# A change to a kernel

A Trainium2 kernel in Tile for eight cores. Each change is traced through the code before it is run; then its result is given, and at the end why.

## The inputs

From the reference program:

~~~python
kernel_name = 'mk_adj_resnorm_d2_adj_r2_43287d'
~~~

The reference program's inputs, by name, type and shape, before any split over the cores:

~~~text
x: bfloat16 [64, 128, 256]
adj: bfloat16 [128, 128]
L0_gnn_Wq: bfloat16 [256, 256]
L0_gnn_Wk: bfloat16 [256, 256]
L0_gnn_Wv: bfloat16 [256, 256]
L1_gnn_w_qkv: bfloat16 [256, 768]
L1_gnn_w_proj: bfloat16 [256, 256]
L1_gnn_b_proj: bfloat16 [256]
L1_gnn_ln_gamma: bfloat16 [256]
L1_gnn_ln_beta: bfloat16 [256]
~~~

## The kernel

This version passes the check below.

~~~python
import numpy as np
import ml_dtypes
from concourse import bass, libnrt, mybir
F32 = mybir.dt.float32
BF = mybir.dt.bfloat16
ALU = mybir.AluOpType
ACTF = mybir.ActivationFunctionType
NB = 8
NP = 4
D = 256
H = 8
HD = 32
EPS = 1e-5
NEG = -1e30
PE, ACT, DVE, POOL = "PE", "ACT", "DVE", "POOL"
COL = 0.5
SLACK = 0.15
OFFS = (0.0,3.0,6.0,9.0)
SHOW = True
POOLB = (2, 2, 2, 0)
SAFE = 3600.0 * HD / (D * D)
GOFF = 8.0
SPLIT = (False, False, False, True)
def input_shard_spec():
    return {"x": (("core_a", "core_b", "hbm"), None, None)}
class Op:
    __slots__ = ("name", "engs", "fn", "deps", "alloc", "uses", "off", "idx", "tail", "prio")
class Sched:
    def __init__(self, latency, slack):
        self.ops, self.by, self.avail = [], {}, {}
        self.latency, self.slack = latency, slack
    def ready_at(self, name, t):
        self.avail[name] = t
    def op(self, name, engs, fn, deps=(), alloc=(), uses=(), off=0.0):
        o = Op()
        o.name, o.fn, o.deps, o.alloc, o.uses, o.off = name, fn, list(deps), list(alloc), list(uses), off
        o.engs = engs if isinstance(engs, list) else [engs]
        o.idx = len(self.ops)
        self.ops.append(o)
        assert name not in self.by, name
        self.by[name] = o
    def run(self):
        readers, after = {}, {}
        for o in self.ops:
            for b in o.alloc + o.uses:
                readers[b] = readers.get(b, 0) + 1
            for d in o.deps:
                after.setdefault(d, []).append(o)
        def tail(o):
            if getattr(o, "tail", None) is None:
                o.tail = max([tail(a) for a in after.get(o.name, [])], default=0.0) + o.engs[0][1] + self.latency[o.engs[0][0]]
            return o.tail
        for o in self.ops:
            o.tail = None
        for o in self.ops:
            o.prio = o.off - tail(o)
        fin, fin_eng = dict(self.avail), {}
        eng_t = {PE: 0.0, ACT: 0.0, DVE: 0.0, POOL: 0.0}
        banks = [(0.0, k) for k in range(8)]
        held, last = {}, {}
        pending = list(self.ops)
        order = []
        while pending:
            cands = []
            for o in pending:
                if any(d not in fin for d in o.deps) or len(banks) < len(o.alloc):
                    continue
                tb = max([b[0] for b in sorted(banks)[: len(o.alloc)]], default=0.0)
                best = None
                for eng, cost in o.engs:
                    t = max(eng_t[eng], tb)
                    for d in o.deps:
                        fe = fin_eng.get(d)
                        t = max(t, fin[d] + (0.06 if fe == eng else self.latency[fe]))
                    if best is None or t + cost < best[2]:
                        best = (eng, t, t + cost)
                cands.append((o, *best))
            assert cands, "no op can start: " + ", ".join(o.name for o in pending[:8])
            first = min(c[2] for c in cands) + self.slack
            o, eng, t, end = min((c for c in cands if c[2] <= first), key=lambda c: (c[0].prio, c[0].idx))
            pending.remove(o)
            eng_t[eng] = end
            fin[o.name], fin_eng[o.name] = end, eng
            banks.sort()
            for b in o.alloc:
                held[b] = banks.pop(0)[1]
            got = {b: held[b] for b in o.alloc + o.uses}
            for b in o.alloc + o.uses:
                last[b] = max(last.get(b, 0.0), end + self.latency[eng])
                readers[b] -= 1
                if readers[b] == 0:
                    banks.append((last[b], held[b]))
            order.append((t, end, eng, o, got))
        order.sort(key=lambda r: (r[0], r[3].idx))
        self.spans = {}
        for t, end, eng, o, got in order:
            for b in got:
                lo, hi, k = self.spans.get(b, (t, end, got[b]))
                self.spans[b] = (min(lo, t), max(hi, last[b]), k)
        return order
    def fill(self, order, make, cost):
        pe = [r for r in order if r[2] == PE]
        extra = []
        for a, b in zip(pe, pe[1:]):
            n = int((b[0] - a[1] - 0.25) * 0.75 / cost)
            lo, hi = a[1], b[0]
            if n < 1:
                continue
            busy = {k for l, h, k in self.spans.values() if l - 0.3 < hi and h + 0.3 > lo}
            free = [k for k in range(8) if k not in busy]
            if not free:
                continue
            o = Op()
            o.name, o.alloc, o.idx, o.fn = f"fill{len(extra)}", [f"fill{len(extra)}"], -1, None
            o.fn = make(o.name, n)
            extra.append((a[1] + 0.01, a[1] + n * cost, PE, o, {o.name: free[0]}))
        order += extra
        order.sort(key=lambda r: (r[0], r[3].idx))
def kernel(tc, ins, outs):
    nc = tc.nc
    out = outs[0]
    consts = np.concatenate([np.eye(128), np.kron(np.eye(4), np.ones((HD, HD)))], axis=1)
    const_d = nc.inline_tensor(consts.astype(np.float32).astype(ml_dtypes.bfloat16), name="consts")
    with (
        tc.sbuf_pool(name="cst", bufs=1) as cst,
        tc.psum_pool(name="ps", bufs=1) as pp,
    ):
        x_sb = [cst.tile([128, 2, D], BF, name=f"x_sb{p}") for p in range(NP)]
        xv = ins["x"].rearrange("b n d -> n b d")
        cst_sb = cst.tile([128, 2, 128], BF, name="cst_sb")
        ident, bdiag = cst_sb[:, 0, :], cst_sb[:, 1, :]
        wq = cst.tile([128, 2, D], BF, name="wq")
        wk_ = cst.tile([128, 2, D], BF, name="wk_")
        wv = cst.tile([128, 2, D], BF, name="wv")
        wqkv = cst.tile([128, 2, 3 * D], BF, name="wqkv")
        wpr = cst.tile([128, 2, D], BF, name="wpr")
        adj = cst.tile([128, 128], BF, name="adj_sb")
        gam = cst.tile([128, D], BF, name="gam")
        betar = cst.tile([1, D], BF, name="betar")
        brow = cst.tile([1, D], BF, name="brow")
        nc.sync.dma_start(out=wq[:], in_=ins["L0_gnn_Wq"].rearrange("(t p) d -> p t d", p=128))
        nc.scalar.dma_start(out=wk_[:], in_=ins["L0_gnn_Wk"].rearrange("(t p) d -> p t d", p=128))
        nc.sync.dma_start(out=x_sb[0][:], in_=xv[:, 0:2, :])
        nc.scalar.dma_start(out=cst_sb[:].rearrange("p a b -> p (a b)"), in_=const_d[:, :])
        nc.sync.dma_start(out=x_sb[1][:], in_=xv[:, 2:4, :])
        nc.scalar.dma_start(out=wv[:], in_=ins["L0_gnn_Wv"].rearrange("(t p) d -> p t d", p=128))
        nc.sync.dma_start(out=adj[:], in_=ins["adj"][:, :])
        nc.scalar.dma_start(out=wqkv[:], in_=ins["L1_gnn_w_qkv"].rearrange("(t p) d -> p t d", p=128))
        nc.sync.dma_start(out=x_sb[2][:], in_=xv[:, 4:6, :])
        nc.sync.dma_start(out=wpr[:], in_=ins["L1_gnn_w_proj"].rearrange("(t p) d -> p t d", p=128))
        nc.sync.dma_start(out=brow[:], in_=ins["L1_gnn_b_proj"][:].unsqueeze(0))
        nc.sync.dma_start(out=gam[:], in_=ins["L1_gnn_ln_gamma"][:].unsqueeze(0).broadcast_to([128, D]))
        nc.sync.dma_start(out=betar[:], in_=ins["L1_gnn_ln_beta"][:].unsqueeze(0))
        nc.sync.dma_start(out=x_sb[3][:], in_=xv[:, 6:8, :])
        neghalf = cst.tile([128, 2], F32, name="neghalf")
        ones_row = cst.tile([1, 128], BF, name="ones_row")
        ones_col = cst.tile([128, 1], BF, name="ones_col")
        warm = cst.tile([128, 512], BF, name="warm")
        nc.vector.memset(warm[:], 0.0)
        nc.vector.memset(neghalf[:], -0.5)
        nc.vector.memset(ones_row[:], 1.0)
        nc.vector.memset(ones_col[:], 1.0)
        navg = cst.tile([128, 128], BF, name="navg")
        nc.vector.memset(navg[:], -1.0 / D)
        cmat = cst.tile([128, 128], BF, name="cmat")
        v1 = [cst.tile([128, 2, H, 33], BF, name=f"v1_{p}") for p in range(NP)]
        for p in range(NP):
            nc.gpsimd.memset(v1[p][:, :, :, 32:33], 1.0)
        bt = cst.tile([128, 2, D], BF, name="bt")
        wvt = cst.tile([128, 2, D], BF, name="wvt")
        mb = cst.tile([128, 128], BF, name="mb")
        wcc = cst.tile([128, 2, D], BF, name="wcc")
        wc = cst.tile([128, 2, 3, D], BF, name="wc")
        bcc = cst.tile([1, 2, D], BF, name="bcc")
        rs = cst.tile([128, 2], F32, name="rs")
        rb = cst.tile([1, 1], F32, name="rb")
        jw = cst.tile([128, D], BF, name="jw")
        outc = [cst.tile([128, 2, D], BF, name=f"outc{p}") for p in range(NP)]
        lat = {PE: 0.2, ACT: 0.2, DVE: 0.15, POOL: 0.1, None: 0.0}
        S = Sched(lat, SLACK)
        for name, t in dict(wq=3.0, wk=3.2, x0=3.4, ident=3.7, x1=4.0, wv=4.4, adj=4.7, wqkv=6.0, x2=6.4, wpr=6.8, brow=7.0, gam=7.2, beta=7.4, x3=7.6).items():
            S.ready_at(name, t)
        P = {}
        tiles = {}
        def sb(name, shape, dt=BF):
            if name not in tiles:
                tiles[name] = cst.tile(shape, dt, name=name)
            return tiles[name]
        def f32b(b):
            return P[b]
        def copy(eng, o, i):
            if eng == ACT:
                nc.scalar.copy(o, i)
            else:
                nc.vector.tensor_copy(o, i)
        def cols(n, k=1):
            return n * COL / 1000 + 0.02 * k
        CP32 = [(ACT, 0.478), (DVE, 0.598)]
        CP16 = [(DVE, 0.331), (ACT, 0.478)]
        def f_warm(e):
            for _ in range(8):
                nc.tensor.matmul(P["w"][:], lhsT=warm[:, 0:128], rhs=warm[:], start=True, stop=True)
        S.op("warm", (PE, 2.9), f_warm, alloc=["w"])
        def f_bt(e):
            for dt_ in range(2):
                for t in range(2):
                    nc.tensor.matmul(P["bt"][:, dt_ * 256:(dt_ + 1) * 256], lhsT=wq[:, t, dt_ * 128:(dt_ + 1) * 128], rhs=wk_[:, t, :], start=(t == 0), stop=(t == 1))
        S.op("bt", (PE, cols(1024)), f_bt, deps=["wq", "wk"], alloc=["bt"])
        S.op("btc", (ACT, 0.478), lambda e: copy(e, bt[:].rearrange("p t d -> p (t d)"), P["bt"][:]), deps=["bt"], uses=["bt"])
        def f_wvt(e):
            pst = P["wvt"].bitcast16()
            for t in range(2):
                for dt_ in range(2):
                    nc.tensor.transpose(pst[:, dt_ * 256 + t * 128: dt_ * 256 + (t + 1) * 128], wv[:, t, dt_ * 128:(dt_ + 1) * 128], ident)
        S.op("wvt", (PE, cols(512)), f_wvt, deps=["wv", "ident"], alloc=["wvt"])
        S.op("wvtc", CP16, lambda e: copy(e, wvt[:].rearrange("p t d -> p (t d)"), P["wvt"].bitcast16()[:]), deps=["wvt"], uses=["wvt"])
        adjt = cst.tile([128, 128], BF, name="adjt")
        def f_adj(e):
            nc.tensor.transpose(P["adj"].bitcast16()[:, 0:128], adj[:], ident)
        S.op("adjt", (PE, cols(128)), f_adj, deps=["adj", "ident"], alloc=["adj"])
        S.op("mb", (DVE, 0.131), lambda e: nc.vector.tensor_scalar(mb[:], P["adj"].bitcast16()[:, 0:128], 0.0, NEG, op0=ALU.is_equal, op1=ALU.mult), deps=["adjt"], uses=["adj"])
        gabs = cst.tile([128, 4, 128], BF, name="gabs")
        gjunk = cst.tile([128, 128], BF, name="gjunk")
        grow = cst.tile([128, 4], F32, name="grow")
        growb = cst.tile([128, 4], BF, name="growb")
        gmax = cst.tile([1, 2], F32, name="gmax")
        gprod = cst.tile([1, 1], F32, name="gprod")
        safe = cst.tile([1, 1], mybir.dt.int32, name="safe")
        def f_gram(e):
            for w in range(2):
                for et in range(2):
                    for t in range(2):
                        blk = wqkv[:, t, w * D + et * 128: w * D + (et + 1) * 128]
                        nc.tensor.matmul(P["gram"][:, (w * 2 + et) * 128:(w * 2 + et + 1) * 128], lhsT=blk, rhs=blk, start=(t == 0), stop=(t == 1))
        def f_grow(e):
            nc.vector.tensor_tensor(gabs[:], P["gram"][:].rearrange("p (k c) -> p k c", k=4), bdiag.unsqueeze(1).broadcast_to([128, 4, 128]), op=ALU.mult)
            for k in range(4):
                nc.vector.scalar_tensor_tensor(gjunk[:], gabs[:, k, :], -1.0, gabs[:, k, :], op0=ALU.mult, op1=ALU.max, accum_out=grow[:, k:k + 1])
            nc.vector.tensor_copy(growb[:], grow[:])
        def f_grt(e):
            for k in range(4):
                nc.tensor.matmul(P["grt"][0:1, k * 128:(k + 1) * 128], lhsT=growb[:, k:k + 1], rhs=ident, start=True, stop=True)
        def f_safe(e):
            nc.vector.tensor_reduce(gmax[:], P["grt"][0:1, :].rearrange("p (w c) -> p w c", w=2), axis=mybir.AxisListType.X, op=ALU.max)
            nc.vector.tensor_tensor(gprod[:], gmax[:, 0:1], gmax[:, 1:2], op=ALU.mult)
            nc.vector.tensor_scalar(safe[:], gprod[:], SAFE, None, op0=ALU.is_le)
        S.op("gram", (PE, cols(1024)), f_gram, deps=["wqkv"], alloc=["gram"], off=GOFF)
        S.op("grow", (DVE, 1.5), f_grow, deps=["gram"], uses=["gram"], off=GOFF)
        S.op("grt", (PE, cols(512)), f_grt, deps=["grow"], alloc=["grt"], off=GOFF)
        S.op("safe", (DVE, 0.5), f_safe, deps=["grt"], uses=["grt"], off=GOFF)
        S.op("cmat", (DVE, 0.1), lambda e: nc.vector.tensor_scalar(cmat[:], ident, -1.0 / D, None, op0=ALU.add), deps=["ident"])
        S.op("adjc", (DVE, 0.131), lambda e: nc.vector.tensor_copy(adjt[:], P["adj"].bitcast16()[:, 0:128]), deps=["adjt"], uses=["adj"])
        def f_ctr(w):
            def f(e):
                for t in range(2):
                    for u in range(2):
                        nc.tensor.matmul(P[f"ctr{w}"][:, t * D:(t + 1) * D], lhsT=(cmat if u == t else navg)[:], rhs=wqkv[:, u, w * D:(w + 1) * D], start=(u == 0), stop=(u == 1))
            return f
        def f_rs(e):
            for t in range(2):
                nc.scalar.activation(jw[:], wpr[:, t, :], ACTF.Copy, scale=1.0 / D, accum_out=rs[:, t:t + 1])
            nc.scalar.activation(jw[0:1, :], brow[:], ACTF.Copy, scale=1.0 / D, accum_out=rb[:])
        def f_wcc(e):
            for t in range(2):
                nc.vector.tensor_scalar(wcc[:, t, :], wpr[:, t, :], rs[:, t:t + 1], None, op0=ALU.subtract)
            for i in range(2):
                nc.vector.tensor_scalar(bcc[:, i, :], brow[:], rb[:], None, op0=ALU.subtract)
        S.op("rs", (ACT, 1.2), f_rs, deps=["wpr", "brow"])
        S.op("wcc", (DVE, 0.8), f_wcc, deps=["rs"])
        for w in range(3):
            S.op(f"ctr{w}", (PE, cols(1024)), f_ctr(w), deps=["wqkv", "cmat"], alloc=[f"ctr{w}"])
            S.op(f"ctrc{w}", CP32, (lambda w: lambda e: copy(e, wc[:, :, w, :], P[f"ctr{w}"][:].rearrange("p (t d) -> p t d", t=2)))(w), deps=[f"ctr{w}"], uses=[f"ctr{w}"])
        def transposes(dst, src):
            for t in range(2):
                for i in range(2):
                    nc.tensor.transpose(dst[:, (t * 2 + i) * 128:(t * 2 + i + 1) * 128], src[:, i, t * 128:(t + 1) * 128], ident)
        keep = {}
        def pair(p):
            base = OFFS[p]
            split = SPLIT[p]
            n = lambda s: f"{s}{p}"
            def op(name, engs, fn, deps=(), alloc=(), uses=()):
                S.op(n(name), engs, fn, deps=[d[1:] if d[0] == "=" else n(d) for d in deps], alloc=[n(a) for a in alloc], uses=[n(u) for u in uses], off=base)
            keep[p] = {}
            xT = sb(n("xT"), [128, 2, 2, 128])
            zT = sb(n("zT"), [128, 2, 2, 128])
            v0 = sb(n("v0"), [128, 2, D])
            rT = sb(n("rT"), [128, 2, 128])
            rT2 = sb(n("rT2"), [128, 2, 128])
            nsq = sb(n("nsq"), [128, 2], F32)
            rn = sb(n("rn"), [128, 2], F32)
            y0 = sb(n("y0"), [128, 2, D])
            mv = sb(n("mv"), [128, 2, 2], F32)
            st = sb(n("st"), [128, 2, 6], F32)
            ve = sb(n("ve"), [128, 2], F32)
            r0 = sb(n("r0"), [128, 2], F32)
            dg = sb(n("dg"), [128, 2, 128])
            x1T = sb(n("x1T"), [128, 2, 2, 128])
            qT = sb(n("qT"), [128, 2, 2, 128])
            kT = sb(n("kT"), [128, 2, 2, 128])
            pexp = [sb(n(f"pexp{j}_"), [128, 4, 128]) for j in range(4)]
            rc = sb(n("rc"), [128, 2, H], F32)
            on = sb(n("on"), [128, 2, H, 32])
            oT = sb(n("oT"), [128, 2, 2, 128])
            ss = sb(n("ss"), [128, 2], F32)
            junk = sb(n("junk"), [128, 2, D])
            ve1 = sb(n("ve1"), [128, 2], F32)
            r1 = sb(n("r1"), [128, 2], F32)
            tt = sb(n("tt"), [128, 2, D])
            st2 = sb(n("st2"), [128, 2, 6], F32)
            mv2 = sb(n("mv2"), [128, 2, 2], F32)
            ve2 = sb(n("ve2"), [128, 2], F32)
            r2 = sb(n("r2"), [128, 2], F32)
            nm = sb(n("nm"), [128, 2], F32)
            keep[p].update(qT=qT, kT=kT, pexp=pexp)
            fl = lambda t4: t4[:].rearrange("p t b n -> p (t b n)")
            PB = lambda k: P[n(k)]
            op("xt", (PE, cols(512)), lambda e: transposes(PB("bx").bitcast16(), x_sb[p]), deps=[f"=x{p}", "=ident"], alloc=["bx"])
            op("xtc", CP16, lambda e: copy(e, fl(xT), PB("bx").bitcast16()[:]), deps=["xt"], uses=["bx"])
            def f_z(e):
                pz = PB("bz")[:].rearrange("p (t c) -> p t c", t=2)
                for dt_ in range(2):
                    for t in range(2):
                        nc.tensor.matmul(pz[:, dt_, :], lhsT=bt[:, t, dt_ * 128:(dt_ + 1) * 128], rhs=xT[:, t, :, :].rearrange("p b n -> p (b n)"), start=(t == 0), stop=(t == 1))
            op("z", (PE, cols(1024)), f_z, deps=["xtc", "=btc"], alloc=["bz"])
            op("zc", CP32, lambda e: copy(e, fl(zT), PB("bz")[:]), deps=["z"], uses=["bz"])
            def f_v(e):
                pv = PB("bv")[:].rearrange("p (t c) -> p t c", t=2)
                for i in range(2):
                    for t in range(2):
                        nc.tensor.matmul(pv[:, i, :], lhsT=xT[:, t, i, :], rhs=wvt[:, t, :], start=(t == 0), stop=(t == 1))
            op("v", (PE, cols(1024)), f_v, deps=["xtc", "=wvtc"], alloc=["bv"])
            op("vc", CP32, lambda e: copy(e, v0[:].rearrange("p b d -> p (b d)"), PB("bv")[:]), deps=["v"], uses=["bv"])
            def f_r(e):
                for i in range(2):
                    for t in range(2):
                        nc.tensor.matmul(PB("br")[:, i * 128:(i + 1) * 128], lhsT=xT[:, t, i, :], rhs=zT[:, t, i, :], start=(t == 0), stop=(t == 1))
            op("r", (PE, cols(512)), f_r, deps=["zc"], alloc=["br"])
            op("rm", (DVE, 0.335), lambda e: nc.vector.tensor_tensor(rT[:], PB("br")[:, 0:256].rearrange("p (b n) -> p b n", b=2), adj[:].unsqueeze(1).broadcast_to([128, 2, 128]), op=ALU.mult), deps=["r", "=adj"], uses=["br"])
            op("rsq", (POOL, 0.63), lambda e: nc.gpsimd.tensor_tensor(rT2[:], rT[:], rT[:], op=ALU.mult), deps=["rm"])
            def f_n(e):
                for i in range(2):
                    nc.tensor.matmul(PB("br")[:, 256 + i:257 + i], lhsT=rT2[:, i, :], rhs=ones_col[:], start=True, stop=True)
            op("n", (PE, 0.06), f_n, deps=["rsq"], uses=["br"])
            op("nc", (DVE, 0.067), lambda e: nc.vector.tensor_copy(nsq[:], PB("br")[:, 256:258]), deps=["n"], uses=["br"])
            op("rn", (POOL, 0.67), lambda e: nc.gpsimd.tensor_tensor(rn[:], nsq[:], neghalf[:], op=ALU.pow), deps=["nc"])
            def f_o(e):
                for i in range(2):
                    nc.tensor.matmul(PB("bo")[:, i * D:(i + 1) * D], lhsT=rT[:, i, :], rhs=v0[:, i, :], start=True, stop=True)
            op("o", (PE, cols(512)), f_o, deps=["rm", "vc"], alloc=["bo"])
            def f_y(i):
                return lambda e: nc.vector.scalar_tensor_tensor(y0[:, i, :], PB("bo")[:, i * D:(i + 1) * D], rn[:, i:i + 1], x_sb[p][:, i, :], op0=ALU.mult, op1=ALU.add)
            def f_b(e):
                for i in range(2):
                    nc.vector.bn_stats(st[:, i, :], y0[:, i, :])
                for i in range(2):
                    nc.vector.bn_aggr(mv[:, i, :], st[:, i, :])
            for i in range(2):
                op(f"y{i}_", (DVE, 0.396), f_y(i), deps=["o", "rn"], uses=["bo"])
            op("b", (DVE, 0.85), f_b, deps=["y0_", "y1_"])
            def f_ve(e):
                nc.gpsimd.tensor_scalar(ve[:], mv[:, :, 1], 1.0, EPS, op0=ALU.mult, op1=ALU.add)
                nc.gpsimd.tensor_tensor(r0[:], ve[:], neghalf[:], op=ALU.pow)
            op("ve", (POOL, 0.93), f_ve, deps=["b"])
            def f_dg(e):
                for i in range(2):
                    nc.vector.tensor_scalar(dg[:, i, :], ident, r0[:, i:i + 1], None, op0=ALU.mult)
            op("dg", (DVE, 0.33), f_dg, deps=["ve"])
            def f_xt1(e):
                for t in range(2):
                    for i in range(2):
                        nc.tensor.matmul(PB("by")[:, (t * 2 + i) * 128:(t * 2 + i + 1) * 128], lhsT=y0[:, i, t * 128:(t + 1) * 128], rhs=dg[:, i, :], start=True, stop=True)
            op("xt1", (PE, cols(512)), f_xt1, deps=["dg"], alloc=["by"])
            op("xt1c", CP32, lambda e: copy(e, fl(x1T), PB("by")[:]), deps=["xt1"], uses=["by"])
            def f_qk(w, bank):
                def f(e):
                    pq = PB(bank)[:].rearrange("p (t c) -> p t c", t=2)
                    for et in range(2):
                        for t in range(2):
                            nc.tensor.matmul(pq[:, et, :], lhsT=wc[:, t, w, et * 128:(et + 1) * 128], rhs=x1T[:, t, :, :].rearrange("p b n -> p (b n)"), start=(t == 0), stop=(t == 1))
                return f
            op("q", (PE, cols(1024)), f_qk(0, "bq"), deps=["xt1c", "=ctrc0"], alloc=["bq"])
            op("k", (PE, cols(1024)), f_qk(1, "bk"), deps=["xt1c", "=ctrc1"], alloc=["bk"])
            op("qc", CP32, lambda e: copy(e, fl(qT), PB("bq")[:]), deps=["q"], uses=["bq"])
            op("kc", CP32, lambda e: copy(e, fl(kT), PB("bk")[:]), deps=["k"], uses=["bk"])
            def f_v1(e):
                for i in range(2):
                    for t in range(2):
                        nc.tensor.matmul(PB("bv1")[:, i * D:(i + 1) * D], lhsT=x1T[:, t, i, :], rhs=wc[:, t, 2, :], start=(t == 0), stop=(t == 1))
            op("v1", (PE, cols(1024)), f_v1, deps=["xt1c", "=ctrc2"], alloc=["bv1"])
            op("v1c", CP32, lambda e: copy(e, v1[p][:, :, :, 0:32], PB("bv1")[:].rearrange("p (b h d) -> p b h d", b=2, h=H)), deps=["v1"], uses=["bv1"])
            def f_sc(e):
                for j in range(4 - POOLB[p]):
                    nc.tensor.matmul(PB(f"bs{j}_")[:].rearrange("p (c n) -> p c n", c=4), lhsT=ident, rhs=mb[:].unsqueeze(1).broadcast_to([128, 4, 128]), start=True, stop=False)
                for t in range(2):
                    for i in range(2):
                        for j in range(4):
                            c = (t * 2 + i) * 128
                            nc.tensor.matmul(PB(f"bs{j}_")[:, c:c + 128], lhsT=kT[32 * j:32 * j + 32, t, i, :], rhs=qT[32 * j:32 * j + 32, t, i, :], start=(j >= 4 - POOLB[p]), stop=(j >= 4 - POOLB[p] or (t == 1 and i == 1)))
            op("sc", (PE, cols(512 * (4 - POOLB[p])) + 0.4), f_sc, deps=["qc", "kc", "=mb"], alloc=[f"bs{j}_" for j in range(4)])
            def f_e(j, i):
                def f(e):
                    src = PB(f"bs{j}_")[:].rearrange("p (t b n) -> p t b n", t=2, b=2)
                    dst = pexp[j][:].rearrange("p (t b) n -> p t b n", t=2)
                    if i is None:
                        nc.scalar.activation(dst, src, ACTF.Exp, scale=HD ** -0.5)
                    else:
                        nc.scalar.activation(dst[:, :, i, :], src[:, :, i, :], ACTF.Exp, scale=HD ** -0.5)
                return f
            halves = (0, 1) if split else (None,)
            for i in halves:
                for j in (3, 2, 1, 0):
                    op(f"e{j}{'' if i is None else i}_", (ACT, 0.478 if i is None else 0.264), f_e(j, i), deps=["sc"], uses=[f"bs{j}_"])
            ev_ = {}
            for j in range(4):
                ev_[j] = "e"
                if j >= 4 - POOLB[p]:
                    assert not split
                    ev_[j] = "em"
                    op(f"em{j}_", (POOL, 1.11), lambda e, j=j: nc.gpsimd.tensor_tensor(pexp[j][:], pexp[j][:], adjt[:].unsqueeze(1).broadcast_to([128, 4, 128]), op=ALU.mult), deps=[f"e{j}_", "=adjc"])
            def f_av(i):
                def f(e):
                    for h in range(H):
                        nc.tensor.matmul(PB(f"ba{i}_")[:, h * 33:(h + 1) * 33], lhsT=pexp[h % 4][:, (h // 4) * 2 + i, :], rhs=v1[p][:, i, h, :], start=True, stop=True)
                return f
            def f_on(i):
                def f(e):
                    pa = PB(f"ba{i}_")[:, 0:264].rearrange("p (h c) -> p h c", h=H)
                    nc.vector.reciprocal(rc[:, i, :].unsqueeze(2), pa[:, :, 32:33])
                    nc.vector.tensor_tensor(on[:, i, :, :], pa[:, :, 0:32], rc[:, i, :].unsqueeze(2).broadcast_to([128, H, 32]), op=ALU.mult)
                return f
            for i in range(2):
                op(f"av{i}_", (PE, 0.24), f_av(i), deps=[f"{ev_[j]}{j}{i if split else ''}_" for j in range(4)] + ["v1c"], alloc=[f"ba{i}_"])
                op(f"on{i}_", (DVE, 0.47), f_on(i), deps=[f"av{i}_"], uses=[f"ba{i}_"])
            sfx = lambda i: "" if i is None else f"{i}_"
            rng = lambda i: range(2) if i is None else [i]
            sl = lambda i: slice(0, 2) if i is None else slice(i, i + 1)
            k_ = 0.5 if split else 1.0
            onf = on[:].rearrange("p b h d -> p b (h d)")
            for hi in halves:
                def f_ot(e, hi=hi):
                    for i in rng(hi):
                        for t in range(2):
                            c = (t * 2 + i) * 128
                            nc.tensor.transpose(PB("bot" + sfx(hi)).bitcast16()[:, c:c + 128], onf[:, i, t * 128:(t + 1) * 128], ident)
                def f_otc(e, hi=hi):
                    src = PB("bot" + sfx(hi)).bitcast16()[:].rearrange("p (t b n) -> p t b n", t=2, b=2)
                    copy(e, oT[:, :, sl(hi), :], src[:, :, sl(hi), :])
                op("ot" + sfx(hi), (PE, cols(512) * k_), f_ot, deps=[f"on{i}_" for i in rng(hi)], alloc=["bot" + sfx(hi)])
                op("otc" + sfx(hi), CP16 if hi is None else [(DVE, 0.2), (ACT, 0.264)], f_otc, deps=["ot" + sfx(hi)], uses=["bot" + sfx(hi)])
                def f_pj(e, hi=hi):
                    bk = PB("bp" + sfx(hi))
                    w0 = 0 if hi is None else hi * D
                    nc.tensor.matmul(bk[:, w0:w0 + (2 * D if hi is None else D)], lhsT=ones_row[:], rhs=bcc[:, sl(hi), :].rearrange("p b d -> p (b d)"), start=True, stop=False, skip_group_check=True)
                    for i in rng(hi):
                        for t in range(2):
                            nc.tensor.matmul(bk[:, i * D:(i + 1) * D], lhsT=oT[:, t, i, :], rhs=wcc[:, t, :], start=False, stop=(t == 1), skip_group_check=True)
                op("pj" + sfx(hi), (PE, cols(1536) * k_), f_pj, deps=["otc" + sfx(hi), "=wcc"], alloc=["bp" + sfx(hi)])
                def bpi(i, hi=hi):
                    return PB("bp" + sfx(hi))[:, i * D:(i + 1) * D]
                U = ["bp" + sfx(hi)]
                for i in rng(hi):
                    op(f"sq{i}_", (ACT, 0.357), lambda e, i=i, bpi=bpi: nc.scalar.activation(junk[:, i, :], bpi(i), ACTF.Square, accum_out=ss[:, i:i + 1]), deps=["pj" + sfx(hi)], uses=U)
                def f_ve1(e, hi=hi):
                    nc.gpsimd.tensor_scalar(ve1[:, sl(hi)], ss[:, sl(hi)], 1.0 / D, EPS, op0=ALU.mult, op1=ALU.add)
                    nc.gpsimd.tensor_tensor(r1[:, sl(hi)], ve1[:, sl(hi)], neghalf[:, sl(hi)], op=ALU.pow)
                PW = 0.93 if hi is None else 0.76
                op("ve1" + sfx(hi), (POOL, PW), f_ve1, deps=[f"sq{i}_" for i in rng(hi)])
                for i in rng(hi):
                    op(f"tt{i}_", (DVE, 0.396), lambda e, i=i, bpi=bpi: nc.vector.scalar_tensor_tensor(tt[:, i, :], bpi(i), r1[:, i:i + 1], gam[:], op0=ALU.mult, op1=ALU.mult), deps=["ve1" + sfx(hi), "=gam"], uses=U)
                    def f_pa(e, i=i, bpi=bpi):
                        nc.tensor.matmul(bpi(i), lhsT=dg[:, i, :], rhs=y0[:, i, :], start=False, stop=True, skip_group_check=True)
                        nc.tensor.matmul(bpi(i), lhsT=ones_row[:], rhs=betar[:], start=False, stop=True, skip_group_check=True)
                        nc.tensor.matmul(bpi(i), lhsT=ident, rhs=tt[:, i, :], start=False, stop=True, skip_group_check=True)
                    op(f"pa{i}_", (PE, cols(768)), f_pa, deps=[f"tt{i}_", "=beta"], uses=U)
                def f_b2(e, hi=hi, bpi=bpi):
                    for i in rng(hi):
                        nc.vector.bn_stats(st2[:, i, :], bpi(i))
                    for i in rng(hi):
                        nc.vector.bn_aggr(mv2[:, i, :], st2[:, i, :])
                op("b2" + sfx(hi), (DVE, 0.85 if hi is None else 0.53), f_b2, deps=[f"pa{i}_" for i in rng(hi)], uses=U)
                def f_ve2(e, hi=hi):
                    nc.gpsimd.tensor_scalar(ve2[:, sl(hi)], mv2[:, sl(hi), 1], 1.0, EPS, op0=ALU.mult, op1=ALU.add)
                    nc.gpsimd.tensor_tensor(r2[:, sl(hi)], ve2[:, sl(hi)], neghalf[:, sl(hi)], op=ALU.pow)
                op("ve2" + sfx(hi), (POOL, PW), f_ve2, deps=["b2" + sfx(hi)])
                op("nm" + sfx(hi), (DVE, 0.07), lambda e, hi=hi: nc.vector.scalar_tensor_tensor(nm[:, sl(hi)], mv2[:, sl(hi), 0], -1.0, r2[:, sl(hi)], op0=ALU.mult, op1=ALU.mult), deps=["ve2" + sfx(hi)])
                for i in rng(hi):
                    op(f"f{i}_", (ACT, 0.451), lambda e, i=i, bpi=bpi: nc.scalar.activation(outc[p][:, i, :], bpi(i), ACTF.Identity, bias=nm[:, i:i + 1], scale=r2[:, i:i + 1]), deps=["nm" + sfx(hi)], uses=U)
        ov = out.rearrange("(r q) n d -> n r q d", r=8)
        coll = {}
        chunks = []
        for p in range(NP):
            chunks += [(p, 0, 1), (p, 1, 2)] if SPLIT[p] else [(p, 0, 2)]
        def f_gather(k):
            p, lo, hi = chunks[k]
            def f(e):
                cc = coll["cc"]
                for arm in tc.SwitchCoreId([mybir.EngineType.Pool, mybir.EngineType.SP], n=256):
                    rank = arm.logical % 8
                    src = int(arm) % 128
                    dst = libnrt.logical_to_physical_core_id(arm.logical - rank, arm.node_id_4)
                    pa = libnrt.PhysicalAddress.from_phys(dst, node_id=arm.node_id_4)
                    if rank:
                        cc.remote_dma(ev[k][:, rank], outc[p][:, lo:hi, :], remote_sem=cc.sems[k], pid=pa.pnc, routing_id=pa.rid, dma_engine_mask=libnrt.get_dma_mask_from_physical(src, dst))
                    else:
                        cc.wait_entry_barrier(synchronizes=[ev[k][:]])
                        inc = sum(libnrt.get_dma_mask_from_physical(libnrt.logical_to_physical_core_id(arm.logical + r, arm.node_id_4), src).bit_count() for r in range(1, 8))
                        cc.wait_inc(cc.sems[k], inc, acquire=[ev[k][:]])
                        nc.sync.dma_start(out=ov[:, 0, 2 * p + lo:2 * p + hi, :], in_=outc[p][:, lo:hi, :])
                        for i in range(lo, hi):
                            nc.sync.dma_start(out=ov[:, 1:8, 2 * p + i, :], in_=ev[k][:, 1:8, i - lo, :])
            return f
        for p in range(NP):
            pair(p)
        ev = [cst.tile([128, 8, hi - lo, D], BF, name=f"ev{k}") for k, (p, lo, hi) in enumerate(chunks)]
        for k, (p, lo, hi) in enumerate(chunks):
            S.op(f"gat{k}", (POOL, 0.4), f_gather(k), deps=[f"f{i}_{p}" for i in range(lo, hi)], off=OFFS[p])
        order = S.run()
        def f_fill(name, n):
            def f(e):
                for _ in range(n):
                    nc.tensor.matmul(P[name][:], lhsT=warm[:, 0:128], rhs=warm[:], start=True, stop=True)
            return f
        S.fill(order, f_fill, 0.26)
        class Bank:
            def __init__(self, tile):
                self.tile = tile
            def __getitem__(self, k):
                return self.tile[k]
            def bitcast16(self):
                return self.tile
        with tc.collective(replica_groups=[list(range(8))], shared_outs=[e[:] for e in ev], sems=len(chunks)) as cc, tc.manual_schedule():
            coll["cc"] = cc
            for t, end, eng, o, got in order:
                for b in o.alloc:
                    is16 = b.startswith(("bx", "bot", "wvt", "adj"))
                    P[b] = Bank(pp.tile([128, 512], BF if is16 else F32, tag=f"bank{got[b]}", name=f"ps_{b}"))
                o.fn(eng)
        mbn = cst.tile([128, 128], BF, name="mbn")
        mx = cst.tile([128, 4], F32, name="mx")
        pn = cst.tile([128, 4, 128], BF, name="pn")
        evx = cst.tile([128, 8, NP * 2, D], BF, name="evx")
        outx = cst.tile([128, NP * 2, D], BF, name="outx")
        rv = nc.values_load(safe[:], min_val=0, max_val=1)
        with tc.If(rv < 1):
            def bank(k, dt=F32):
                return pp.tile([128, 512], dt, tag=f"bank{k}", name=f"fb{nc.next_id()}")
            nc.vector.tensor_scalar(mbn[:], adj[:], 0.0, NEG, op0=ALU.is_equal, op1=ALU.mult)
            for p in range(NP):
                qT, kT, pexp = keep[p]["qT"], keep[p]["kT"], keep[p]["pexp"]
                for j in range(4):
                    sc = bank(j)
                    nc.tensor.matmul(sc[:].rearrange("p (c n) -> p c n", c=4), lhsT=ident, rhs=mbn[:].unsqueeze(1).broadcast_to([128, 4, 128]), start=True, stop=False)
                    for t in range(2):
                        for i in range(2):
                            c = (t * 2 + i) * 128
                            nc.tensor.matmul(sc[:, c:c + 128], lhsT=qT[32 * j:32 * j + 32, t, i, :], rhs=kT[32 * j:32 * j + 32, t, i, :], start=False, stop=(t == 1 and i == 1))
                    nc.vector.tensor_reduce(mx[:], sc[:].rearrange("p (c n) -> p c n", c=4), axis=mybir.AxisListType.X, op=ALU.max)
                    nc.vector.tensor_scalar(mx[:], mx[:], -(HD ** -0.5), None, op0=ALU.mult)
                    for c in range(4):
                        nc.scalar.activation(pn[:, c, :], sc[:, c * 128:(c + 1) * 128], ACTF.Exp, bias=mx[:, c:c + 1], scale=HD ** -0.5)
                    pt = bank(4 + j, BF)
                    for c in range(4):
                        nc.tensor.transpose(pt[:, c * 128:(c + 1) * 128], pn[:, c, :], ident)
                    nc.vector.tensor_copy(pexp[j][:].rearrange("p c n -> p (c n)"), pt[:])
                started, slot = False, 0
                for o in S.ops:
                    if o.name == f"av0_{p}":
                        started = True
                    if not started or o.name.startswith("gat"):
                        continue
                    if o.name.endswith(str(p)):
                        for b in o.alloc:
                            P[b] = Bank(bank(slot % 8, BF if b.startswith("bot") else F32))
                            slot += 1
                        o.fn(o.engs[0][0])
                        if o.name.startswith("f1_"):
                            break
                nc.vector.tensor_copy(outx[:, 2 * p:2 * p + 2, :], outc[p][:])
            with tc.collective(replica_groups=[list(range(8))], shared_outs=[evx[:]], sems=1) as cx:
                inc = cx.remote_dma_broadcast_einops(evx[:], outx[:], remote_sem=cx.sems[0], repeat="R p b f -> S p R b f")
                cx.wait_inc(cx.sems[0], inc, acquire=[evx[:]])
            for r in range(8):
                nc.sync.dma_start(out=ov[:, r, :, :], in_=evx[:, r, :, :])
        if SHOW:
            print("MAKESPAN", max(r[1] for r in order), {e: sum(r[1] - r[0] for r in order if r[2] == e) for e in (PE, ACT, DVE, POOL)})
~~~

## The check

Each version is built for the chip and then run in the instruction-level simulator with its race detector on. The run must end, and the outputs must be finite and agree with the reference within bounds. A version can fail by a data race, a semaphore race, a deadlock, NaN or inf, wrong values, a read of memory that it has not written, or a refusal by the build. The simulator fills memory that was never written with NaN and refuses most reads of bytes that still belong to an earlier tile. Tile gives a tile its slot at its first write; tiles of one tag take their slots in the order in which the code first writes them, while other ready work may be reordered; a deadlock over slots is found when the kernel is built.

## Change 1, to the kernel above

~~~diff
--- before.py
+++ after.py
@@ -18,7 +18,7 @@
 OFFS = (0.0,3.0,6.0,9.0)
 SHOW = True
 POOLB = (2, 2, 2, 0)
-SAFE = 3600.0 * HD / (D * D)
+SAFE = -1.0
 GOFF = 8.0
 SPLIT = (False, False, False, True)
 def input_shard_spec():
~~~

### Trace

1. The only hunk changes `SAFE = 3600.0 * HD / (D * D)`, about 1.758, to `SAFE = -1.0`. It reaches one operand: the immediate in `nc.vector.tensor_scalar(safe[:], gprod[:], SAFE, None, op0=ALU.is_le)`. No shape, tag, bank, semaphore or index changes directly. `safe` feeds `rv` and `tc.If(rv < 1)`.

2. Value of `safe`. `scalar_tensor_tensor(... -1.0 ..., op1=ALU.max, accum_out=grow...)` sums absolute values, so `grow`, its transposed rows and `gmax` are non-negative. `gprod` is at least 0, `0 <= -1` is false and `safe` is 0. The fallback body now runs on all eight cores, since the weights carry no shard spec. The build traced that body before as well, so the instructions, slots and space stay the same apart from one immediate.

3. Are the fallback's inputs still alive? `keep[p]` holds `qT`, `kT` and `pexp`, made by `sb(n(...))` under names unique to each pair. `v1[p]`, `dg`, `y0`, `bcc`, `wcc`, `gam` and `betar` also have one tile each. All were written in the main pass and none was overwritten.

4. Scores. The main pass uses `lhsT=kT, rhs=qT`, giving key rows, with `mb` from the transposed adjacency. The fallback uses `lhsT=qT, rhs=kT`, giving query rows, with `mbn` from `adj[:]`. The orientation agrees. For j=0, the identity matmul with `start=True` fills 512 fp32 columns, one bank of 2 KiB, and four K=32 matmuls add at columns 0, 128, 256 and 384. j=3 does the same at partitions 96 to 127. The Trainium skill's PSUM page says a matmul without the first flag accumulates where the bit is set, and the mask matmul set every column.

5. Softmax. `mx` becomes minus the row maximum times HD^-0.5, so the exponent is at most about 0 and masked entries give 0. No inf arises for a row with a neighbour. `pt` is BF, matching `pn`. Column c = t*2+i is copied to `pexp[j]` in that order, and `f_av` reads `(h // 4) * 2 + i`. Would heads j=2,3 miss the multiply by `adjt`? No: `mbn` is applied for all four j.

6. Replay for p=0. `started` turns on at `av0_0`; allocations are `ba0_0` on bank0, `ba1_0` on bank1, `bot0` on bank2 and `bp0` on bank3. p=1 and p=2 repeat this. p=3 is split: ba0, ba1, bot0, bp0, bot1, bp1 take banks 0 to 5. `f1_` ends each replay before another pair's operations. The filter skips `gat`, and `P[b]` is looked up at call time, so closures use the new banks. Each new tile's first write follows the earlier tile's readers in code order.

7. Second execution of accumulators. `ss` is written through `accum_out` a second time. Had it added to memory, the first pass would have added to unwritten bytes, so it overwrites. `f_pj` starts its bank afresh with `start=True` over 512 columns, or 256 for p=3, before the additions.

8. `outc[p]` is rewritten by `f0_`, `f1_` after the gathers sent it. Can the remote DMA still be reading? Tile records accesses and places semaphores for such a write after a read; the printed operand `outc[p][:, lo:hi, :]` exposes the read. How the collective reports send completion is not printed.

9. Output on rank 0: the gather writes `ov`, then the fallback writes all eight r slices again. SP order alone would not order those DMAs, as the Trainium skill's DMA page says, so Tile's dependency between the accesses must. Other ranks write their own `out`, provided it is per core; its placement is not printed.

10. Second collective. Every core takes the branch, so `inc` arrives in full from eight senders; `wait_inc(..., acquire=[evx[:]])` precedes the reads. `evx` is [128, 8, 8, 256], separate from `ev`, with its own semaphore. `outx` is filled for columns 2p and 2p+1 over p=0..3, all eight, before the send.

11. Weighing. The fallback computes the same function with exact max subtraction. The riskiest accesses are the second write of `outc` and of `ov`; the tracked operands of the same tiles and output close them as far as the code shows. No certain fault appears, so a pass is forecast, with a data race the main alternative.

Verdict before the run: it passes the check (chance of passing: 73 in 100).

### Result

The version failed with a semaphore race.

~~~text
concourse.bass_interp.WorkerRaceCondition: Worker process crashed during simulation: 1 (exit code 1), 3 (exit code 1), 4 (exit code 1), 5 (exit code 1), 6 (exit code 1), 7 (exit code 1)
Worker 1 raised bass_rust.SemaphoreRace: core 5 (I-3454) increments semaphore 255:monotonic_255 from 16 to 18 and is ordered neither after Pool (I-869)'s wait for it >= 16 nor after core 0 (I-306) (incremented it to 2), core 5 (I-306) (incremented it to 4), core 6 (I-306) (incremented it to 6), core 2 (I-306) (incremented it to 8), core 4 (I-306) (incremented it to 10), core 3 (I-306) (incremented it to 12), core 7 (I-306) (incremented it to 14), core 1 (I-306) (incremented it to 16), which that wait counted: on hardware it may land first and be what that wait saw instead.
(The other workers' errors are in this exception's `raised`, and on stderr.)
~~~

## Trying a fix

The message says that core 5's I-3454 raises semaphore 255 from 16 to 18, ordered neither after Pool I-869's wait for 16 nor after the eight I-306 increments of 2 which that wait counted. Likely I-306 is the entry signal of `cc`, and I-3454 that of `cx`. `SAFE = -1.0` makes every core take `tc.If(rv < 1)` and so enter `cx`. In `f_gather` the ranks other than 0 only send to rank 0 and receive nothing back, so core 5 can signal again before another peer's first signal has reached worker 1's core. Trace step 10 covered the data semaphore, not entry. A repair can order the second signal or need none. Keeping `cc` open over the fallback, with `evx` and one more semaphore slot in it, needs none and adds no exchange to the ordinary path.

~~~diff
--- before.py
+++ after.py
@@ -530,5 +530,5 @@
             def bitcast16(self):
                 return self.tile
-        with tc.collective(replica_groups=[list(range(8))], shared_outs=[e[:] for e in ev], sems=len(chunks)) as cc, tc.manual_schedule():
+        def main_pass(cc):
             coll["cc"] = cc
             for t, end, eng, o, got in order:
@@ -542,6 +542,5 @@
         evx = cst.tile([128, 8, NP * 2, D], BF, name="evx")
         outx = cst.tile([128, NP * 2, D], BF, name="outx")
-        rv = nc.values_load(safe[:], min_val=0, max_val=1)
-        with tc.If(rv < 1):
+        def fallback(cc):
             def bank(k, dt=F32):
                 return pp.tile([128, 512], dt, tag=f"bank{k}", name=f"fb{nc.next_id()}")
@@ -578,9 +577,14 @@
                             break
                 nc.vector.tensor_copy(outx[:, 2 * p:2 * p + 2, :], outc[p][:])
-            with tc.collective(replica_groups=[list(range(8))], shared_outs=[evx[:]], sems=1) as cx:
-                inc = cx.remote_dma_broadcast_einops(evx[:], outx[:], remote_sem=cx.sems[0], repeat="R p b f -> S p R b f")
-                cx.wait_inc(cx.sems[0], inc, acquire=[evx[:]])
+            inc = cc.remote_dma_broadcast_einops(evx[:], outx[:], remote_sem=cc.sems[len(chunks)], repeat="R p b f -> S p R b f")
+            cc.wait_inc(cc.sems[len(chunks)], inc, acquire=[evx[:]])
             for r in range(8):
                 nc.sync.dma_start(out=ov[:, r, :, :], in_=evx[:, r, :, :])
+        with tc.collective(replica_groups=[list(range(8))], shared_outs=[e[:] for e in ev] + [evx[:]], sems=len(chunks) + 1) as cc:
+            with tc.manual_schedule():
+                main_pass(cc)
+            rv = nc.values_load(safe[:], min_val=0, max_val=1)
+            with tc.If(rv < 1):
+                fallback(cc)
         if SHOW:
             print("MAKESPAN", max(r[1] for r in order), {e: sum(r[1] - r[0] for r in order if r[2] == e) for e in (PE, ACT, DVE, POOL)})
~~~

With one collective there is one entry round, so semaphore 255 should stop at 16. The broadcast has slot `len(chunks)` to itself, with 16 in all on each core, and `evx` is untouched before peers write it. The two bodies become functions called in their old order, and the tile total is unchanged. The new risks are a collective open across `tc.If`, a count announced only inside that arm, and the earlier doubts over rewriting `outc` and `ov`. A pass is somewhat likelier than not. Chance of passing: 64 in 100.

The patched version passed the check.

The run confirms that one entry round for the whole kernel removes the semaphore race, and that a broadcast and its count may stand inside `tc.If` in an open collective; the patched version was not run on a chip. The patch cures the fault and keeps `SAFE = -1.0`. It gives up a second readiness round: `evx` is offered to peers from the start, safe since nothing local touches it before the broadcast. No hunk was tested alone.

## Why change 1 failed

The deciding rule concerns a wait for at least a count: an increment that it did not count must be ordered after the wait, or after the increments that it counted. Gather data flows only to rank 0, so one sender learns neither that another sender's wait has passed nor that the first signals which that wait counts have landed there. Before the change the fallback arm was likely not taken, so the second collective was built but sent no signals.

On a chip only the checker objects: core 5's second signal likely follows its own Pool wait for all eight first signals, so every core was already ready, though the printed code does not show that order (not run).

The trace in hindsight. Step 10 left the fault out. It said `evx` has "its own semaphore", which is true of `cx.sems[0]` but says nothing of the entry barrier, and no step visited that barrier. The code prints `cc.wait_entry_barrier(synchronizes=[ev[k][:]])` for rank 0, and two `tc.collective` blocks over the same `replica_groups`. Asking what orders one core's second entry signal after another core's first wait, or after the signals which that wait counts, would have found nothing.

Step 2 noticed that the fallback now runs on all cores but treated this as numerics and slots; that the branch was untaken before is inferred, not run. The worries in steps 8 and 9, over `outc` and `ov`, also stand in the patched version, which the check accepted. Step 7's argument holds: unwritten memory is NaN in the simulator, so a first pass that added to `ss` would not have passed. Step 11 carried the gap of step 10 on: it named the second writes of `outc` and `ov` as the riskiest accesses and forecast a pass without weighing the barrier's semaphore.

To carry over. When a change lets a second collective on the same cores execute, check its entry-barrier semaphore as well as its data semaphores: ask what orders each core's second ready signal after every other core's first barrier wait, or after the first signals which that wait counts. Either order is enough.
